# A change to a kernel

A Trainium2 kernel in Tile for eight cores. Each change is traced through the code before it is run; then its result is given, and at the end why.

## The inputs

From the reference program:

~~~python
kernel_name = 'mk_decoder_postln_d1_seqx_r2_634e94'
~~~

The reference program's inputs, by name, type and shape, before any split over the cores:

~~~text
x: bfloat16 [2, 2048, 512]
ctx_1024: bfloat16 [2, 77, 512]
L0_attn_qkv_w: bfloat16 [512, 1536]
L0_attn_qkv_b: bfloat16 [1536]
L0_attn_proj_w: bfloat16 [512, 512]
L0_attn_proj_b: bfloat16 [512]
L0_xattn_Wq: bfloat16 [512, 512]
L0_xattn_Wk: bfloat16 [512, 512]
L0_xattn_Wv: bfloat16 [512, 512]
L0_xattn_Wo: bfloat16 [512, 512]
L0_xattn_bo: bfloat16 [512]
L0_xattn_gx: bfloat16 [512]
L0_xattn_bx: bfloat16 [512]
L0_xattn_gl: bfloat16 [512]
L0_xattn_bl: bfloat16 [512]
L0_ffn_router_w: bfloat16 [8, 512]
L0_ffn_w1: bfloat16 [8, 512, 2048]
L0_ffn_b1: bfloat16 [8, 2048]
L0_ffn_w2: bfloat16 [8, 2048, 512]
L0_ffn_b2: bfloat16 [8, 512]
~~~

## The kernel

This version passes the check below. Parts that the changes do not touch are left out, as marked.

~~~python
import numpy as np
import ml_dtypes
import concourse.bass as bass
import concourse.mybir as mybir
from concourse.kernels.custom_comms.mesh import tile_mesh_allgather_device, tile_mesh_alltoall_device
F32, BF, F16, I32 = mybir.dt.float32, mybir.dt.bfloat16, mybir.dt.float16, mybir.dt.int32
ACT = mybir.ActivationFunctionType
OP = mybir.AluOpType
AX = mybir.AxisListType
SYNC = mybir.DependencyInfo(mybir.DependencyClass.Sync, mybir.DependencyReason.DATA)
GROUPS = [list(range(8))]
ALL = ("core_a", "core_b", "hbm")
EPS = 1e-5
SHIFT = 45.0
W = 516
CAP = 768
NB = CAP // 128
CAPA = 384
NA = CAPA // 128
NK = 3
def input_shard_spec():
    return {
        "x": ("core_a", None, None),
        "ctx_1024": ("core_a", None, None),
        "L0_ffn_w1": (ALL, None, None),
        "L0_ffn_b1": (ALL, None),
        "L0_ffn_w2": (ALL, None, None),
        "L0_ffn_b2": (ALL, None),
    }
def kernel(tc, ins, outs):
    nc = tc.nc
    V, S, G, T = nc.vector, nc.scalar, nc.gpsimd, nc.tensor
# ... lines 33 to 37 left out
    def const(arr, name):
        return nc.inline_tensor(arr, name=name)
    eye = np.eye(128)
    c_idb = const(eye.astype(ml_dtypes.bfloat16), "c_idb")
# ... lines 42 to 53 left out
    c_cf = const(cfa, "c_cf")
    from contextlib import ExitStack
    with ExitStack() as es:
        P1 = es.enter_context(tc.sbuf_pool(name="p1", bufs=1))
        P2 = es.enter_context(tc.sbuf_pool(name="p2", bufs=2))
        PP = es.enter_context(tc.psum_pool(name="pp", bufs=1))
        ppool = ExitStack()
        PS = ppool.enter_context(tc.psum_pool(name="ps", bufs=1))
        DR = es.enter_context(tc.tile_pool(name="dr", bufs=1, space=bass.MemoryType.DRAM))
        xpool = ExitStack()
        PX = xpool.enter_context(tc.sbuf_pool(name="px", bufs=1))
        def ps_m(shape, dt=F32):
            return PP.tile(shape, dt, tag="m", bufs=2, name="ps_m")
        xin = []
        xsh = ins["x"][:, :, :].rearrange("o (q t p) d -> q p (o t) d", q=4, p=128)
        for q in range(4):
            xin.append(PX.tile([128, 4, 512], BF, tag=f"xin{q}", bufs=1, name=f"xin{q}"))
        nc.sync.dma_start(xin[0][:], xsh[0])
        idb = P1.tile([128, 128], BF, name="idb")
        nc.scalar.dma_start(idb[:], c_idb[:, :])
        wqkv = PX.tile([128, 3, 4, 128], BF, name="wqkv")
# ... lines 75 to 77 left out
        vq = PX.tile([2, 128], BF, name="vq")
# ... lines 79 to 81 left out
        cf = P1.tile([128, 11], F32, name="cf")
        nc.scalar.dma_start(cf[:], c_cf[bass.ds(pid, 1), :, :].rearrange("o p c -> (o p) c"))
        eid, io8 = cf[:, 0:1], cf[:, 1:9]
        vr = PX.tile([68, 128], BF, name="vr")
# ... lines 86 to 90 left out
        ones = P1.tile([128, 128], BF, name="ones")
        V.memset(ones[:], 1.0)
        wide = P1.tile([128, 512], BF, name="wide")
        V.memset(wide[:], 0.0)
        idh = P1.tile([128, 128], F16, name="idh")
        V.tensor_copy(idh[:], idb[:])
        bqk32 = P1.tile([128, 2], F32, name="bqk32")
        lnp = P1.tile([128, 4, 4], F32, name="lnp")
        b1 = P1.tile([128, 16], F32, name="b1")
        bvT = PX.tile([128, 4], BF, name="bvT")
        bpr = PX.tile([1, 512], BF, name="bpr")
        rw = P1.tile([128, 4, 8], BF, name="rw")
        def qk_bias():
            pt = ps_m([128, 2], BF)
            T.transpose(pt[:], vq[:], idb[0:2, 0:2])
            V.tensor_copy(bqk32[:], pt[:])
        def small_vectors():
            pt = ps_m([128, 68], BF)
            T.transpose(pt[:], vr[:], idb[0:68, 0:68])
            V.tensor_copy(lnp[:].rearrange("p a b -> p (a b)"), pt[:, 0:16])
            V.tensor_copy(b1[:], pt[:, 16:32])
            V.tensor_copy(bvT[:], pt[:, 64:68])
            V.tensor_copy(rw[:], pt[:, 32:64].rearrange("p (e k) -> p k e", k=4))
        xown = P1.tile([128, 4, 512], BF, name="xown")
        nc.sync.dma_start(xown[:], ins["x"][:, :, :].rearrange("o (q g p) d -> g p (o q) d", q=4, g=4)[bass.ds(g, 1)].rearrange("o p q d -> (o p) q d"))
        wp = P1.tile([128, 4, 512], BF, name="wp")
        nc.sync.dma_start(wp[:], ins["L0_attn_proj_w"][:, :].rearrange("(k p) n -> p k n", p=128))
        def row(name, key, n=512):
            t = P1.tile([1, n], BF, name=name)
            nc.sync.dma_start(t[:], ins[key][:].rearrange("(o n) -> o n", o=1))
            return t
        bp = row("bp", "L0_attn_proj_b")
        bo = row("bo", "L0_xattn_bo")
        b2 = P1.tile([1, 512], BF, name="b2")
        nc.sync.dma_start(b2[:], ins["L0_ffn_b2"][:, :])
        ctx = P1.tile([77, 512], BF, name="ctx")
        nc.sync.dma_start(ctx[:], ins["ctx_1024"][:, :, :].rearrange("o m d -> (o m) d"))
        def kmat(name, key):
            t = (PX if name in ("wk", "wv") else P1).tile([128, 4, 512], BF, name=name)
            nc.sync.dma_start(t[:], ins[key][:, :].rearrange("(k p) n -> p k n", p=128))
            return t
        wk, wv = kmat("wk", "L0_xattn_Wk"), kmat("wv", "L0_xattn_Wv")
        wq, wo = kmat("wq", "L0_xattn_Wq"), kmat("wo", "L0_xattn_Wo")
        cb = P1.tile([128, 3, 128], BF, name="cb")
# ... lines 135 to 137 left out
        w1 = P1.tile([128, 4, 2048], BF, name="w1")
        w2 = P1.tile([128, 16, 512], BF, name="w2")
        def newton_rsqrt(vv, n, tag):
            p = vv.shape[0]
            y = P2.tile([p, n], F32, name="nt_y" + tag)
            t = P2.tile([p, n], F32, name="nt_t" + tag)
            V.tensor_scalar(y[:].bitcast(I32), vv.bitcast(I32), -0.5, 1597463007.0, op0=OP.mult, op1=OP.add)
            for _ in range(3):
                V.tensor_tensor(t[:], y[:], y[:], op=OP.mult)
                V.scalar_tensor_tensor(t[:], t[:], -0.5, vv, op0=OP.mult, op1=OP.mult)
                V.scalar_tensor_tensor(y[:], t[:], 1.5, y[:], op0=OP.add, op1=OP.mult)
            return y
        def stats(src, p, tag):
            st = P2.tile([p, 6], F32, name="st" + tag)
            mv = P2.tile([p, 2], F32, name="mv" + tag)
            V.bn_stats(st[:], src)
            V.bn_aggr(mv[:], st[:])
            return mv
        euler = P1.tile([128, 8], F32, name="euler")
        V.memset(euler[:], float(np.e))
        mhalf = P1.tile([128, 2], F32, name="mhalf")
        V.memset(mhalf[:], -0.5)
        def rs_pair(mv, p, tag):
            vv = P2.tile([p, 2], F32, name="vv" + tag)
            rs = P2.tile([p, 2], F32, name="rs" + tag)
            V.tensor_scalar(vv[:, 0:1], mv[:, 1:2], 1.0, EPS, op0=OP.mult, op1=OP.add)
            V.tensor_scalar(vv[:, 1:2], mv[:, 1:2], 1.0 + EPS, EPS * EPS, op0=OP.mult, op1=OP.add)
            G.tensor_tensor(rs[:], vv[:], mhalf[0:p], op=OP.pow)
            return rs
        qTs = [[P1.tile([128, 512], F16, name=f"qT{i}_{j}") for j in range(2)] for i in range(4)]
        kTs = [P1.tile([128, 512], F16, name=f"kT{i}") for i in range(4)]
        vs = [P1.tile([128, 4, 128], BF, name=f"v{i}") for i in range(4)]
        xTs = [PX.tile([128, 4, 512], BF, name=f"xT{i}") for i in range(4)]
        def proj_q(i):
            p = ps_m([128, 512])
            for k in range(4):
                T.matmul(p[:], wqkv[:, 0, k], xTs[i][:, k], start=(k == 0), stop=(k == 3))
            for j in range(2):
                V.tensor_scalar(qTs[i][j][:], p[:], bqk32[:, 0:1], cf[:, 9 + j : 10 + j], op0=OP.add, op1=OP.mult)
        def proj_k(i):
            p = ps_m([128, 512])
            for k in range(4):
                T.matmul(p[:], wqkv[:, 1, k], xTs[i][:, k], start=(k == 0), stop=(k == 3))
            V.tensor_scalar(kTs[i][:], p[:], bqk32[:, 1:2], None, op0=OP.add)
        def x_transpose(i, t2):
            pt = ps_m([128, 4, 256], BF)
            for t in range(2):
                for k in range(4):
                    T.transpose(pt[:, k, t * 128 : (t + 1) * 128], xin[i][:, t2 * 2 + t, k * 128 : (k + 1) * 128], idb[:])
            V.tensor_copy(xTs[i][:, :, t2 * 256 : (t2 + 1) * 256], pt[:])
        def proj_v(i):
            p = ps_m([128, 4, 128])
            for t in range(4):
                for k in range(4):
                    T.matmul(p[:, t], xTs[i][:, k, t * 128 : (t + 1) * 128], wqkv[:, 2, k], start=(k == 0), stop=(k == 3))
            V.tensor_copy(vs[i][:], p[:])
        def qkv(i):
            x_transpose(i, 0)
            yield 1
            x_transpose(i, 1)
            yield 1
            proj_k(i)
            yield 1
            proj_v(i)
            yield 1
        def later_q(lo, hi):
            for i in range(lo, hi):
                proj_q(i)
                yield 1
        class Fill:
            def __init__(self):
                self.q, self.now, self.due, self.pe, self.scale = [], 0, None, True, 1
            def add(self, gen, delay=0, pe=True):
                self.q.append((self.now + delay, pe, gen))
            def step(self, pe=True):
                self.now += 1
                ran = False
                while self.q:
                    start, first_pe, gen = self.q[0]
                    if self.due is None:
                        due, need = start, first_pe
                    else:
                        due, need = self.due, self.pe
                    if self.now < due or (need and not pe):
                        break
                    ran = True
                    try:
                        v = next(gen)
                        v = v if isinstance(v, int) else v[0]
                        self.due, self.pe = self.now + abs(v) * self.scale, v > 0
                    except StopIteration:
                        self.q.pop(0)
                        self.due = None
                return ran
            def drain(self):
                while self.q:
                    self.step()
        fill, fill2 = Fill(), Fill()
        scores, probs, acc = {}, {}, {}
        chk = P1.tile([128, 96], F32, name="chk")
        def warm(n):
            w = PS.tile([128, 512], F32, tag="s", bufs=2, name="warm")
            for _ in range(n):
                T.matmul(w[:], ones[:], wide[:], start=True, stop=True)
        negmax, sel4 = {}, []
        def row_max(r):
            if not sel4:
                t = PX.tile([8, 8, 128], BF, name="sel4")
                V.tensor_copy(t[:], idb[0:8, 0:8].unsqueeze(2).broadcast_to([8, 8, 128]))
                sel4.append(t)
            nmx = PX.tile([128, 4, 4], BF, name="nmx")
            for qt in range(4):
                for hp in range(2):
                    for h in range(2):
                        r0 = h * 64
                        m2 = P2.tile([128, 2], F32, name="m2")
                        for half in range(2):
                            s = PS.tile([128, 2, 512], F32, tag="s", bufs=2, name="s")
                            for j in range(2):
                                T.matmul(s[:, j], qTs[r][hp][r0 : r0 + 64, qt * 128 : qt * 128 + 128], kTs[half * 2 + j][r0 : r0 + 64, :], start=True, stop=True)
                            V.tensor_reduce(m2[:, half : half + 1], s[:].rearrange("p a b -> p (a b)"), op=OP.max, axis=AX.X)
                        m1 = P2.tile([128, 1], F32, name="m1")
                        V.tensor_reduce(m1[:], m2[:], op=OP.max, axis=AX.X)
                        V.tensor_scalar(nmx[:, qt, hp * 2 + h : hp * 2 + h + 1], m1[:], -1.0, None, op0=OP.mult)
            pt = ps_m([4, 512], BF)
            for qt in range(4):
                T.transpose(pt[:, qt * 128 : qt * 128 + 128], nmx[:, qt], idb[:])
            nmT = PX.tile([4, 512], BF, name="nmT", bufs=2)
            V.tensor_copy(nmT[:], pt[:])
            negmax[r] = nmT
        def s_mm(r, kc, hp):
            s = PS.tile([128, 2, 512], F32, tag="s", bufs=2, name="s")
            kb, kk = kc // 4, (kc % 4) * 128
            for h in range(2):
                r0 = h * 64
                T.matmul(s[:, h], kTs[kb][r0 : r0 + 64, kk : kk + 128], qTs[r][hp][r0 : r0 + 64, :], start=True, stop=r not in negmax)
                if r in negmax:
                    T.matmul(s[:, h], sel4[0][0:4, hp * 2 + h], negmax[r][:], start=False, stop=True)
            scores[r, kc, hp] = s
        def s_exp(r, kc, hp):
            pt = PX.tile([128, 2, 512], BF, name="pt", bufs=6)
            S.activation(pt[:], scores.pop((r, kc, hp))[:], ACT.Exp, bias=0.0 if r in negmax else -SHIFT, scale=float(32 ** -0.5))
            probs[r, kc, hp] = pt
        def av_mm(r, kc, quiet=False):
            if kc == 0:
                acc[r] = (PP.tile([128, 512], F32, name="o"), PP.tile([128, 512], F32, name="sm"))
            o, sm = acc[r]
            pts = [probs.pop((r, kc, hp)) for hp in range(2)]
            for w in range(2):
                for h in range(4):
                    r0 = h * 32
                    lhs = vs[kc // 4][:, kc % 4, r0 : r0 + 32] if w == 0 else ones[:, 0:32]
                    T.matmul((o if w == 0 else sm)[r0 : r0 + 32, :], lhs, pts[h % 2][:, h // 2], start=(kc == 0), stop=(kc == 15), tile_position=(0, r0))
            if quiet and 0 < kc < 15:
                T.matmul(sm[0:32, 0:256], wide[:, 0:32], pts[0][:, 0, 0:256], start=False, stop=False, tile_position=(0, 0))
        def finish(r):
            o, sm = acc.pop(r)
            if r < 3:
                ob = PX.tile([128, 512], F32, name="ob")
                V.tensor_copy(ob[:], o[:])
            else:
                ob = o
            tr = PX.tile([128, 512], F32, name="tr")
# ... lines 301 to 303 left out
            rx = PX.tile([128, 512], F32, name="rx")
            V.tensor_copy(rx[:].rearrange("p (j i) -> p j i", i=32), rq.unsqueeze(2).broadcast_to([128, 16, 32]))
            rc = PX.tile([128, 512], F32, name="rc")
            V.transpose(rc[:], rx[:])
            snd = P2.tile([128, 2, 4, 128], BF, name="snd")
            V.tensor_tensor(snd[:, 0].rearrange("p a b -> p (a b)"), ob[:], rc[:], op=OP.mult)
            V.tensor_copy(snd[:, 1], snd[:, 0])
            return snd[:].rearrange("p b q t -> p (b q) t")
        def attention(on_round):
            seq = [(r, kc) for r in range(4) for kc in range(16)]
            s_mm(0, 0, 0)
            s_mm(0, 0, 1)
            proj_v(0)
            ran = True
            for i, (r, kc) in enumerate(seq):
                for hp in range(2):
                    s_exp(r, kc, hp)
                    if hp == 0 and i > 0:
                        av_mm(*seq[i - 1], quiet=not ran)
                        ran = False
                        if kc == 0:
                            on_round(r - 1, finish(r - 1))
                    ran |= fill.step(pe=hp == 0 or i > 13)
                    ran |= fill2.step()
                    if i + 1 < len(seq):
                        s_mm(*seq[i + 1], hp)
            av_mm(3, 15)
            while fill2.q:
                fill2.step()
        KT = P1.tile([128, 4, 77], BF, name="KT")
        Vc = P1.tile([77, 8, 65], BF, name="Vc")
        wqs = P1.tile([128, 4, 512], BF, name="wqs")
        xpb = P1.tile([128, 4, 512], F32, name="xpb")
        bob = P1.tile([128, 512], F32, name="bob")
        bqc = P1.tile([128, 4], F32, name="bqc")
        def setup():
            small_vectors()
            mv = stats(ctx[:], 77, "c")
            vv = P2.tile([77, 1], F32, name="vvc")
            V.tensor_scalar(vv[:], mv[:, 1:2], 1.0, EPS, op0=OP.mult, op1=OP.add)
            rsc = P2.tile([77, 1], F32, name="rsc")
            G.tensor_tensor(rsc[:], vv[:], mhalf[0:77, 0:1], op=OP.pow)
            blb = PX.tile([128, 4], BF, name="blb")
# ... lines 347 to 350 left out
            cn = PX.tile([77, 512], BF, name="cn")
# ... lines 352 to 356 left out
            cT = PX.tile([128, 4, 77], BF, name="cT")
# ... lines 358 to 376 left out
            p = ps_m([128, 512])
            T.matmul(p[:], ones[0:1, :], bpr[:], start=True, stop=True)
            for r in range(4):
                V.tensor_tensor(xpb[:, r], p[:], xown[:, r], op=OP.add)
            p = ps_m([128, 512])
            T.matmul(p[:], ones[0:1, :], bo[:], start=True, stop=True)
            V.tensor_copy(bob[:], p[:])
            yield 2
# ... lines 385 to 390 left out
        evs = P1.tile([128, 4, 8], F32, name="evs")
        agx = DR.tile([4, 8, 128, W], F16, name="agx")
        agf = DR.tile([4, 8, 128, 512], BF, name="agf")
        fins = [P1.tile([128, 512], BF, name=f"fin{r}") for r in range(4)]
        def phase2(r, rcv, safe=False):
            rsel = P2.tile([128, 4, 128], BF, name="rsel")
# ... lines 397 to 403 left out
            res = P2.tile([128, 512], F32, name="res", bufs=1)
# ... lines 405 to 407 left out
            z = P2.tile([128, 512], BF, name="z", bufs=1)
            V.tensor_scalar(z[:], res[:], mv[:, 0:1], rs[:, 1:2], op0=OP.subtract, op1=OP.mult)
            x1 = P2.tile([128, 512], F32, name="x1", bufs=1)
# ... lines 411 to 416 left out
            lT = P2.tile([128, 4, 128], BF, name="lT", bufs=1)
# ... lines 418 to 425 left out
            QT = P2.tile([128, 4, 128], BF, name="QT", bufs=1)
# ... lines 427 to 429 left out
            if r == 3 and not safe:
                ready = P2.tile([1, 1], F32, name="exp_ready")
                S.activation(ready[:], mhalf[0:1, 0:1], ACT.Exp)
            pe = P2.tile([77, 2, 4, 128], BF, name="pe", bufs=1)
            sx = [ps_m([77, 4, 128]) for _ in range(2)]
            if safe:
                xmT = []
                for par in range(2):
                    sq = PS.tile([128, 4, 77], F32, tag="s", bufs=2, name="sq")
                    for m in range(4):
                        T.matmul(sq[:, m], QT[64 * par : 64 * par + 64, m], KT[64 * par : 64 * par + 64, m], start=True, stop=True)
                    mq = P2.tile([128, 4], F32, name="mq")
                    V.tensor_reduce(mq[:], sq[:], op=OP.max, axis=AX.X)
                    mn = P2.tile([128, 4], BF, name="mn")
                    V.tensor_scalar(mn[:], mq[:], -1.0, None, op0=OP.mult)
                    st = PS.tile([4, 128], BF, tag="s", bufs=2, name="sqt")
                    T.transpose(st[:], mn[:], idb[:])
                    t = PX.tile([4, 128], BF, name="xmT", bufs=2)
                    V.tensor_copy(t[:], st[:])
                    xmT.append(t)
            for m in range(4):
                for par in range(2):
                    T.matmul(sx[par][:, m], KT[64 * par : 64 * par + 64, m], QT[64 * par : 64 * par + 64, m], start=True, stop=not safe)
                    if safe:
                        T.matmul(sx[par][:, m], sel4[0][0:4, m, 0:77], xmT[par][:], start=False, stop=True)
            yield -1, 0, 0.55
            for par in range(2):
                S.activation(pe[:, par], sx[par][:], ACT.Exp, scale=0.125)
            yield 3, 1.3, 0
            an = P2.tile([128, 4, 2, 64], BF, name="an", bufs=1)
            for par in range(2):
                pa = ps_m([128, 4, 65])
                for m in range(4):
                    T.matmul(pa[:, m], pe[:, par, m], Vc[:, 2 * m + par], start=True, stop=True)
                rx8 = chk[:, 64 + r * 8 + par * 4 : 68 + r * 8 + par * 4]
                V.reciprocal(rx8, pa[:, :, 64])
# ... lines 466 to 470 left out
            aT = P2.tile([128, 4, 128], BF, name="aT", bufs=1)
# ... lines 472 to 478 left out
            res2 = P2.tile([128, 512], F32, name="res2", bufs=1)
# ... lines 480 to 482 left out
            xx = P2.tile([128, W], F16, name="xx")
# ... lines 484 to 490 left out
            xr = P2.tile([128, 4, 128], F16, name="xr", bufs=1)
# ... lines 492 to 496 left out
            nm = P2.tile([128, 1], F32, name="nm")
            V.tensor_reduce(nm[:], lg[:], op=OP.max, axis=AX.X)
            nn = P2.tile([128, 1], F32, name="nn")
            V.tensor_scalar(nn[:], nm[:], -1.0, None, op0=OP.mult)
            eq = P2.tile([128, 8], F32, name="eq")
            V.tensor_scalar(eq[:], lg[:], nm[:], None, op0=OP.is_ge)
            V.tensor_tensor(eq[:], eq[:], io8, op=OP.mult)
            ev = P2.tile([128, 1], F32, name="ev")
# ... lines 505 to 508 left out
            el = P2.tile([128, 8], F32, name="el")
            se = P2.tile([128, 1], F32, name="se")
            if r > 1 and not safe:
                V.tensor_scalar(el[:], lg[:], nn[:], None, op0=OP.add)
                ex = P2.tile([128, 8], F32, name="ex")
                G.tensor_tensor(ex[:], euler[:], el[:], op=OP.pow)
                V.tensor_reduce(se[:], ex[:], op=OP.add, axis=AX.X)
            else:
                S.activation(el[:], lg[:], ACT.Exp, bias=nn[:], accum_out=se[:])
            V.reciprocal(se[:], se[:])
            V.tensor_copy(xx[:, 512:513], se[:])
            V.memset(xx[:, 513:W], 0.0)
            tile_mesh_allgather_device(tc, agx[r], xx[:], "R p f -> S R p f", replica_groups=GROUPS, stream="x")
            if r == 1 and not safe:
                fill2.add(route_a(), 4)
                fill2.add(early_slots(), 26)
        onesf = P1.tile([128, 32], F32, name="onesf")
        V.memset(onesf[:], 1.0)
        agrows = agx[:].rearrange("r R p w -> (r R p) w")
        doneA = P1.tile([128, 32], BF, name="doneA")
        V.memset(doneA[:], 0.0)
        blocks = {}
        def flat(ap):
            return ap.rearrange("p (b r g) -> p r b g", b=2, r=4)
        def natural(ap, r=4):
            return ap.rearrange("p (r b g) -> p r b g", r=r, b=2)
        def rank(mk, n, pos, base, tag, pool):
            pp = ps_m([128, 2, n])
            T.matmul(pp[:, 0], tri, mk, start=True, stop=True)
            T.matmul(pp[:, 1], ones[:], mk, start=True, stop=True)
            tot = pool.tile([128, n + 1], F32, name="tot" + tag)
            if base is None:
                V.memset(tot[:, 0:1], -1.0)
                base = -1.0
            else:
                V.tensor_copy(tot[:, 0:1], base)
            V.tensor_tensor_scan(tot[:, 1 : n + 1], onesf[:, 0:n], pp[:, 1], base, op0=OP.mult, op1=OP.add)
            V.tensor_tensor(pos, pp[:, 0], tot[:, 0:n], op=OP.add)
            return tot[:, n : n + 1]
        def split(pos, n, tag, pool):
            posi = pool.tile([128, 2, n], I32, name="posi" + tag)
            V.tensor_copy(posi[:, 0], pos)
            V.tensor_scalar(posi[:, 1], posi[:, 0], 127, None, op0=OP.bitwise_and)
            lob = pool.tile([128, n], BF, name="lob" + tag)
            V.tensor_copy(lob[:], posi[:, 1])
            hi = pool.tile([128, n], F32, name="hi" + tag)
            V.tensor_tensor(hi[:], pos, lob[:], op=OP.subtract)
            return lob, hi
        def one_hot(oh, lob):
            n = lob.shape[1]
            V.tensor_tensor(oh, io.unsqueeze(1).broadcast_to([128, n, 128]), lob.unsqueeze(2).broadcast_to([128, n, 128]), op=OP.is_equal)
        def tables(rhs, hi, mk, c0, hs):
            n = mk.shape[1]
            for i, h in enumerate(hs):
                V.scalar_tensor_tensor(rhs[:, :, 3, i], hi, 128.0 * h, mk, op0=OP.is_equal, op1=OP.mult)
            for c in range(3):
                V.tensor_tensor(rhs[:, :, c], rhs[:, :, 3], tabP[:, c, c0 : c0 + n].unsqueeze(2).broadcast_to([128, n, len(hs)]), op=OP.mult)
        def indices(oh, rhs, nb, names, tag, pool, extra=0, kept=None, counts=None):
            nt = rhs.shape[2]
# ... lines 568 to 571 left out
            ixf = pool.tile([128, nt, nb], F32, name="ixf" + tag)
            V.tensor_copy(ixf[:].rearrange("p c h -> p (c h)"), ip[:])
            gii = P1.tile([128, nb], I32, name="gii" + tag)
            V.scalar_tensor_tensor(gii[:], ixf[:, 0], 128.0, ixf[:, 1], op0=OP.mult, op1=OP.add)
            for b, nm in enumerate(names):
                xg = (P1 if tag == "a" else pool).tile([128, W], F16, name="xg" + nm)
                G.indirect_dma_start(xg[:], None, agrows, bass.IndirectOffsetOnAxis(gii[:, b : b + 1], 0))
                blocks[nm] = dict(xg=xg, b=b, kept=None if kept is None else ixf[:, 4, b : b + 1])
            oi = pool.tile([128, nb], F32, name="oi" + tag)
            V.scalar_tensor_tensor(oi[:], ixf[:, 2], 128.0, ixf[:, 1], op0=OP.mult, op1=OP.add)
            ep = pool.tile([128, nb], F32, name="ep" + tag)
            V.tensor_scalar(ep[:], ixf[:, 3], -8192.0, 8192.0, op0=OP.mult, op1=OP.add)
            oii = pool.tile([128, nb + extra], I32, name="oii" + tag)
# ... lines 585 to 588 left out
            oall = P1.tile([128, 8, nb + extra], I32, name="oall" + tag)
            tile_mesh_allgather_device(tc, oall[:], oii[:], "R p f -> S p R f", replica_groups=GROUPS, stream="e")
            for nm in names:
                blocks[nm]["oall"] = oall
            return oall
        def route_a():
            mk = PX.tile([128, 16], BF, name="mka")
            V.tensor_scalar(mk[:], evs[:, 0:2].rearrange("p r R -> p (r R)"), eid, None, op0=OP.is_equal)
            yield 1
            pos = PX.tile([128, 16], F32, name="posa")
# ... lines 599 to 602 left out
            rhs = PX.tile([128, 16, 4, NA], BF, name="rhsa")
            tables(rhs, hi[:], mk[:], 0, range(NA))
            oh = PX.tile([128, 16, 128], BF, tag="xin0", bufs=1, name="oha")
# ... lines 606 to 608 left out
            yield 2
            indices(oh, rhs, NA, [f"A{b}" for b in range(NA)], "a", PX)
            yield 1
        cnt = P1.tile([128, NK], F32, name="cnt")
        nk = P1.tile([128, 32], F32, name="nk")
        def route_b(pool):
            mk = pool.tile([128, 32], BF, name="mkb")
            V.tensor_scalar(mk[:, 0:24], evs[:, 0:3].rearrange("p r R -> p (r R)"), eid, None, op0=OP.is_equal)
            V.tensor_tensor(mk[:, 0:24], mk[:, 0:24], doneA[:, 0:24], op=OP.subtract)
            yield 1, 2.5, 0
            pos = pool.tile([128, 32], F32, name="posb")
            end = rank(mk[:, 0:24], 24, pos[:, 0:24], None, "e", pool)
            base = pool.tile([128, 1], F32, name="base")
            V.tensor_scalar(base[:], end, 255.0, None, op0=OP.max)
            lob, hi = split(pos[:, 0:24], 24, "e", pool)
            rhs = pool.tile([128, 24, 4, 2], BF, name="rhse")
            tables(rhs, hi[:], mk[:, 0:24], 0, (0, 1))
            oh = pool.tile([128, 32, 128], BF, name="ohb")
            for b0 in range(0, 24, 4):
                yield 1, 0, 0
                one_hot(oh[:, b0 : b0 + 4], lob[:, b0 : b0 + 4])
            yield 1, 0, 0
            indices(oh[:, 0:24], rhs, 2, ["E0", "E1"], "e", pool)
            yield 1, 0, 0.8
            mT = pool.tile([128, 4, 256], F16, name="mT2")
            for j in range(2):
                to_slots(blocks[f"E{j}"]["xg"], mT, j)
            mTs["E0"] = mT
            yield 1, 0, 0.6
            rhl = pool.tile([128, 32, 5, 2], BF, name="rhsl")
            tables(rhl[:, 0:24], hi[:], mk[:, 0:24], 0, (2, 3))
            t2 = pool.tile([128, 96], F32, name="t2")
            V.tensor_scalar(t2[:], chk[:], 1e-30, None, op0=OP.is_ge)
            yield "late"
            m2 = pool.tile([128, 32], BF, name="m2")
            V.tensor_scalar(mk[:, 24:32], evs[:, 3], eid, None, op0=OP.is_equal)
            V.tensor_scalar(flat(m2[:]), evs[:].rearrange("p r (b g) -> p r b g", b=2), eid, None, op0=OP.is_equal)
            yield 1, 0.4, 0
            rank(mk[:, 24:32], 8, pos[:, 24:32], base[:], "l", pool)
            lobl, hil = split(pos[:, 24:32], 8, "l", pool)
            posf = pool.tile([128, 32], F32, name="posf")
            rank(m2[:], 32, posf[:], None, "f", pool)
            one_hot(oh[:, 24:32], lobl[:])
            kept = pool.tile([128, 32], BF, name="kept")
            V.tensor_scalar(natural(kept[:]), flat(posf[:]), float(CAP), None, op0=OP.is_lt)
            tables(rhl[:, 24:32], hil[:], mk[:, 24:32], 24, (2, 3))
            V.tensor_tensor(rhl[:, :, 4], rhl[:, :, 3], kept[:].unsqueeze(2).broadcast_to([128, 32, 2]), op=OP.mult)
            def counts():
                V.scalar_tensor_tensor(t2[:], chk[:], 1e26, t2[:], op0=OP.is_le, op1=OP.mult)
                V.tensor_reduce(cnt[:, 0:1], t2[:], op=OP.add, axis=AX.X)
                V.tensor_scalar(nk[:], evs[:].rearrange("p r R -> p (r R)"), eid, None, op0=OP.is_equal)
                V.scalar_tensor_tensor(nk[:], kept[:], 0.0, nk[:], op0=OP.is_equal, op1=OP.mult)
                t1 = pool.tile([128, 32], F32, name="t1b")
                V.tensor_reduce(t1[:], rhl[:, :, 3], op=OP.add, axis=AX.X)
                V.tensor_tensor(t1[:], nk[:], t1[:], op=OP.is_gt)
                V.tensor_reduce(cnt[:, 1:2], t1[:], op=OP.add, axis=AX.X)
                t3 = pool.tile([128, 32], F32, name="t3b")
                V.tensor_tensor(t3[:], kept[:], mk[:], op=OP.mult)
                V.scalar_tensor_tensor(t3[:], pos[:], 512.0, t3[:], op0=OP.is_ge, op1=OP.mult)
                V.tensor_reduce(cnt[:, 2:3], t3[:], op=OP.add, axis=AX.X)
            yield 1, 3.6, 0.2
            late["oall"] = indices(oh, rhl, 2, ["L0", "L1"], "l", pool, NK, True, counts)
            yield 1, 4.0, 2.0
            for j in range(2):
                mT = pool.tile([128, 4, 128], F16, name=f"mTl{j}")
                to_slots(blocks[f"L{j}"]["xg"], mT, 0)
                mTs[f"L{j}"] = mT
            yield 1, 0, 0.6
        def route_all(pool):
            m2 = pool.tile([128, 32], BF, name="m2r")
            mk = pool.tile([128, 32], BF, name="mkr")
            V.tensor_scalar(mk[:], evs[:].rearrange("p r R -> p (r R)"), eid, None, op0=OP.is_equal)
            V.tensor_copy(flat(m2[:]), natural(mk[:]))
            posf = pool.tile([128, 32], F32, name="posfr")
            rank(m2[:], 32, posf[:], None, "r", pool)
            pos = pool.tile([128, 32], F32, name="posr")
            V.tensor_copy(natural(pos[:]), flat(posf[:]))
            lob, hi = split(pos[:], 32, "r", pool)
            rhs = pool.tile([128, 32, 4, NB], BF, name="rhsr")
            tables(rhs, hi[:], mk[:], 0, range(NB))
            oh = pool.tile([128, 32, 128], BF, name="ohr")
            one_hot(oh[:], lob[:])
            indices(oh, rhs, NB, [f"R{b}" for b in range(NB)], "r", pool)
        late = {}
        def to_slots(xg, mT, j):
            pt = ps_m([128, 4, 128], F16)
            for k in range(4):
                T.transpose(pt[:, k], xg[:, k * 128 : (k + 1) * 128], idh[:])
            V.tensor_copy(mT[:, :, j * 128 : (j + 1) * 128], pt[:])
        def ffn_in(mT, hT, n):
            cut = 4 if n < 256 else 2
            for f in range(16):
                ph = PS.tile([128, 512], F32, tag="s", bufs=4, name="ph")
                for k in range(4):
                    T.matmul(ph[:, 0:n], w1[:, k, f * 128 : (f + 1) * 128], mT[:, k], start=(k == 0), stop=(k == 3))
                    if k % cut == cut - 1 and k < 3:
                        yield cut * (n / 1950 + 0.017)
                S.activation(hT[:, f], ph[:, 0:n], ACT.Gelu, bias=b1[:, f : f + 1])
                yield cut * (n / 1950 + 0.017)
        def ffn_out(hT, j, tag):
            py = PP.tile([128, 512], F32, tag=tag, name="py" + tag)
            T.matmul(py[:], ones[0:1, :], b2[:], start=True, stop=False)
            for f in range(16):
                T.matmul(py[:], hT[:, f, j * 128 : (j + 1) * 128], w2[:, f], start=False, stop=(f == 15))
                if f % 2 and f < 15:
                    yield 0.53
            return py
        def finish_rows(py, blk):
            xg = blk["xg"]
            pr = P2.tile([128, 1], F32, name="pr")
            if blk["kept"] is None:
                V.tensor_copy(pr[:], xg[:, 512:513])
            else:
                V.tensor_tensor(pr[:], xg[:, 512:513], blk["kept"], op=OP.mult)
            yield 0
            zz = P2.tile([128, 512], F32, name="zz")
            V.scalar_tensor_tensor(zz[:], py[:], pr[:], xg[:, 0:512], op0=OP.mult, op1=OP.add)
            yield 0.5
            mv = stats(zz[:], 128, "m")
            vv = P2.tile([128, 1], F32, name="vvm")
            V.tensor_scalar(vv[:], mv[:, 1:2], 1.0, EPS, op0=OP.mult, op1=OP.add)
            rs = P2.tile([128, 1], F32, name="rsm")
            G.tensor_tensor(rs[:], vv[:], mhalf[:, 0:1], op=OP.pow)
            yield 1.3
            ro = PM.tile([128, 512], BF, name="ro", bufs=3)
            V.tensor_scalar(ro[:], zz[:], mv[:, 0:1], rs[:, 0:1], op0=OP.subtract, op1=OP.mult)
            return ro
        pool_q, mTs = [], {}
        groups = set()
        def scatter(idx, src, group):
            sc = G.indirect_dma_start(out_flat, bass.IndirectOffsetOnAxis(idx, 0), src, None, bounds_check=4095, oob_is_err=False).ins
            if group in groups:
                tc.declare_no_dep(sc, group=group, reason="rows of different tokens differ")
            groups.add(group)
            tc.add_to_no_dep_group(group, sc)
        def send(blk, ro, group, now):
            yr = PM.tile([128, 8, 512], BF, name="yr", bufs=3)
            def go():
                tile_mesh_allgather_device(tc, yr[:], ro[:], "R p f -> S p R f", replica_groups=GROUPS, stream="y")
            def row(R):
                return lambda: scatter(blk["oall"][:, R, blk["b"] : blk["b"] + 1], yr[:, R], group)
            pool_q.append((now + 0.7, 0.1, go))
            for R in range(8):
                pool_q.append((now + 6.0, 0.96, row(R)))
        clock = dict(t=0.0, pool=0.0)
        def pump(everything=False):
            while pool_q and (everything or max(pool_q[0][0], clock["pool"]) <= clock["t"]):
                ready, cost, fn = pool_q.pop(0)
                clock["pool"] = max(clock["pool"], ready) + cost
                fn()
        def tick(us):
            clock["t"] += us
            pump()
        def experts(names, group):
            def start(g):
                mT = mTs.get(g[0])
                if mT is None:
                    mT = PM.tile([128, 4, 128 * len(g)], F16, name=f"mT{len(g)}", bufs=2)
                    for j, nm in enumerate(g):
                        to_slots(blocks[nm]["xg"], mT, j)
                    yield 0.3 * len(g)
                hT = PM.tile([128, 16, 128 * len(g)], BF, name=f"hT{len(g)}", bufs=2)
                yield from ffn_in(mT, hT, 128 * len(g))
                return hT
            pend = []
            def drain(us):
                for p in list(pend):
                    p[1] -= us
                    while p[1] <= 0:
                        try:
                            p[1] += next(p[0]) + 1e-6
                        except StopIteration as e:
                            send(p[2], e.value, group, clock["t"])
                            pend.remove(p)
                            break
            def body():
                nxt, n = None, 0
                for i, g in enumerate(names):
                    while nxt is None and g[0] not in mTs and g[0] not in blocks:
                        yield None
                    hT = yield from (nxt or start(g))
                    nxt = None
                    if i + 1 < len(names) and names[i + 1][0] in mTs:
                        nxt = start(names[i + 1])
                        for _ in range(3):
                            c = next(nxt)
                            yield c
                    for j, nm in enumerate(g):
                        py = yield from ffn_out(hT, j, ("o", "sm")[n % 2])
                        n += 1
                        yield 0.5
                        pend.append([finish_rows(py, blocks[nm]), 0.2, blocks[nm]])
            for c in body():
                yield c
                drain(c or 0.3)
            while pend:
                yield 0.3
                drain(0.3)
        def store_round(r):
            yd = PM.tile([128, 8, 512], BF, name="yd", bufs=2)
            tile_mesh_allgather_device(tc, yd[:], fins[r][:], "R p f -> S p R f", replica_groups=GROUPS, stream="f")
            for b in range(2):
                nc.sync.dma_start(out_flat[b * 2048 + r * 512 : b * 2048 + r * 512 + 512, :].rearrange("(g p) d -> p g d", p=128), yd[:, b * 4 : b * 4 + 4])
        def drop_rows():
            nka = PM.tile([128, 8, 32], F32, name="nka")
            tile_mesh_allgather_device(tc, nka[:], nk[:], "R p f -> S p R f", replica_groups=GROUPS, stream="e")
            sm = PM.tile([128, 32], F32, name="nks")
            V.tensor_reduce(sm[:], nka[:].rearrange("p R c -> p c R"), op=OP.add, axis=AX.X)
            V.tensor_scalar(sm[:], sm[:], -8192.0, 8192.0, op0=OP.mult, op1=OP.add)
            rw_ = PM.tile([128, 32], F32, name="rows")
            V.scalar_tensor_tensor(rw_[:], tabP[:, 2], 128.0, tabP[:, 1], op0=OP.mult, op1=OP.add)
            ri = PM.tile([128, 32], I32, name="rowi")
            V.tensor_tensor(ri[:], sm[:], rw_[:], op=OP.add)
            for r in range(4):
                yd = PM.tile([128, 8, 512], BF, name="yd", bufs=2)
                tile_mesh_allgather_device(tc, yd[:], fins[r][:], "R p f -> S p R f", replica_groups=GROUPS, stream="f")
                for R in range(8):
                    scatter(ri[:, r * 8 + R : r * 8 + R + 1], yd[:, R], "drop")
        def redo_code():
            pf = P1.tile([128, 8, NK], BF, name="pf")
            V.tensor_copy(pf[:], late["oall"][:, :, 2 : 2 + NK])
            pk = ps_m([128, 8, NK])
            T.matmul(pk[:], ones[:], pf[:], start=True, stop=True)
            fl = P1.tile([1, 3, 8], F32, name="fl")
            V.tensor_scalar(fl[:, 0], pk[0:1, :, 0], 128.0 * 96, 4.0, op0=OP.is_lt, op1=OP.mult)
            V.tensor_scalar(fl[:, 1], pk[0:1, :, 1], 0.0, None, op0=OP.is_gt)
            V.tensor_scalar(fl[:, 2], pk[0:1, :, 2], 0.0, 2.0, op0=OP.is_gt, op1=OP.mult)
            for i in (1, 2):
                V.tensor_tensor(fl[:, 0], fl[:, 0], fl[:, i], op=OP.add)
            cm = P1.tile([1, 1], F32, name="cm")
            V.tensor_reduce(cm[:], fl[:, 0], op=OP.max, axis=AX.X)
            ci = P1.tile([1, 1], I32, name="ci")
            V.tensor_copy(ci[:], cm[:])
            return ci
        def run(gen):
            for _ in gen:
                pass
        def redo_all():
            for r in range(4):
                row_max(r)
                for kc in range(16):
                    for hp in range(2):
                        s_mm(r, kc, hp)
                        s_exp(r, kc, hp)
                    av_mm(r, kc)
                rcv = P2.tile([128, 8, 128], BF, name="rcv")
                tile_mesh_alltoall_device(tc, rcv[:], finish(r), replica_groups=GROUPS, stream="a")
                run(phase2(r, rcv, safe=True))
        def redo_moe():
            for r in range(4):
                store_round(r)
            route_all(PM)
            run(experts([[f"R{b}"] for b in range(NB)], "redo"))
            pump(True)
        def merge(crit, work):
            due = 0.0
            for v in crit:
                if isinstance(v, str):
                    continue
                _, lat, pe = v
                tick(pe)
                due = max(due, clock["t"] + lat)
                while clock["t"] < due:
                    c = next(work, None)
                    tick(due - clock["t"] if c is None else c)
        def on_round(r, snd):
            rcv = P2.tile([128, 8, 128], BF, name="rcv")
            tile_mesh_alltoall_device(tc, rcv[:], snd, replica_groups=GROUPS, stream="a")
            if r == 0:
                nc.sync.dma_start(w1[:], ins["L0_ffn_w1"][:, :, :].rearrange("o (k p) f -> p (o k) f", p=128))
                nc.sync.dma_start(w2[:], ins["L0_ffn_w2"][:, :, :].rearrange("o (k p) d -> p (o k) d", p=128))
            fill.add(phase2(r, rcv), 7, pe=False)
        ET = mybir.EngineType
        with tc.manual_schedule(engines={ET.PE, ET.Activation, ET.DVE, ET.Pool}):
            warm(8)
            for t2 in range(2):
                x_transpose(0, t2)
            warm(4)
            qk_bias()
            proj_k(0)
            proj_q(0)
            for i in range(1, 4):
                fill.add(qkv(i))
            mTa = [P1.tile([128, 4, 128], F16, name=f"mTa{b}") for b in range(NA)]
            def early_slots():
                for b in range(NA):
                    pt = ps_m([128, 4, 128], F16)
                    xg = blocks[f"A{b}"]["xg"]
                    for k in range(4):
                        T.transpose(pt[:, k], xg[:, k * 128 : (k + 1) * 128], idh[:])
                    V.tensor_copy(mTa[b][:], pt[:])
                    yield 2
            fill.add(later_q(1, 2))
            fill.add(later_q(2, 4), 33)
            fill2.add(setup(), 18)
            attention(on_round)
            assert not fill2.q
            rcv = P2.tile([128, 8, 128], BF, name="rcv")
            tile_mesh_alltoall_device(tc, rcv[:], finish(3), replica_groups=GROUPS, stream="a")
            xpool.close()
            ppool.close()
            PS = ppool.enter_context(tc.psum_pool(name="pt", bufs=1))
            mpool = ExitStack()
            PM = mpool.enter_context(tc.sbuf_pool(name="pm", bufs=1, reuse_waits="tile"))
            mTs.update((f"A{b}", mTa[b]) for b in range(NA))
            def chain():
                yield 1, 4.2, 0
                for _, _, gen in fill.q:
                    yield from gen
                late_gen = route_b(PM)
                next(late_gen)
                yield 1, 3.5, 0
                next(late_gen)
                yield 1, 1.5, 0.1
                pieces = {0: 2, 3: 1, 5: 3, 8: 1, 10: 1, 12: 1}
                for k, v in enumerate(phase2(3, rcv)):
                    for _ in range(pieces.get(k, 0)):
                        w = next(late_gen)
                        v = v if isinstance(w, str) else (v[0], v[1], v[2] + w[2])
                    yield v
                yield 1, 4.2, 0
                yield from late_gen
            work = experts([["A0"], ["A1"], ["A2"], ["E0", "E1"], ["L0"], ["L1"]], "scatter")
            merge(chain(), work)
            for k, c in enumerate(work):
                tick(c)
                if k == 12:
                    ci = redo_code()
            pump(True)
            mpool.close()
        ppool.close()
        code = nc.values_load(ci[:], min_val=0, max_val=7)
        with tc.If(code > 0):
            with tc.If(code < 2) as few:
                with tc.sbuf_pool(name="pf", bufs=1) as PM:
                    drop_rows()
            with few.Else():
                with tc.If(code > 3):
                    with tc.sbuf_pool(name="pa", bufs=1) as PX, tc.psum_pool(name="pv", bufs=1) as PS:
                        redo_all()
                with tc.sbuf_pool(name="pg", bufs=1) as PM, tc.psum_pool(name="pw", bufs=1) as PS:
                    redo_moe()
~~~

## The check

Each version is built for the chip and then run in the instruction-level simulator with its race detector on. The run must end, and the outputs must be finite and agree with the reference within bounds. A version can fail by a data race, a semaphore race, a deadlock, NaN or inf, wrong values, a read of memory that it has not written, or a refusal by the build. The simulator fills memory that was never written with NaN and refuses most reads of bytes that still belong to an earlier tile. Tile gives a tile its slot at its first write; tiles of one tag take their slots in the order in which the code first writes them, while other ready work may be reordered; a deadlock over slots is found when the kernel is built.

## Change 1, to the kernel above

~~~diff
--- before.py
+++ after.py
@@ -643,7 +643,7 @@
             m2 = pool.tile([128, 32], BF, name="m2")
             V.tensor_scalar(mk[:, 24:32], evs[:, 3], eid, None, op0=OP.is_equal)
             V.tensor_scalar(flat(m2[:]), evs[:].rearrange("p r (b g) -> p r b g", b=2), eid, None, op0=OP.is_equal)
-            yield 1, 0.4, 0
+            yield 1, 0.3, 0
             rank(mk[:, 24:32], 8, pos[:, 24:32], base[:], "l", pool)
             lobl, hil = split(pos[:, 24:32], 8, "l", pool)
             posf = pool.tile([128, 32], F32, name="posf")
@@ -720,7 +720,6 @@
                 V.tensor_copy(pr[:], xg[:, 512:513])
             else:
                 V.tensor_tensor(pr[:], xg[:, 512:513], blk["kept"], op=OP.mult)
-            yield 0
             zz = P2.tile([128, 512], F32, name="zz")
             V.scalar_tensor_tensor(zz[:], py[:], pr[:], xg[:, 0:512], op0=OP.mult, op1=OP.add)
             yield 0.5
@@ -750,9 +749,9 @@
             pool_q.append((now + 0.7, 0.1, go))
             for R in range(8):
                 pool_q.append((now + 6.0, 0.96, row(R)))
-        clock = dict(t=0.0, pool=0.0)
+        clock = dict(t=0.0, pool=0.0, free=0.0, next=1e9, hold=False)
         def pump(everything=False):
-            while pool_q and (everything or max(pool_q[0][0], clock["pool"]) <= clock["t"]):
+            while pool_q and not clock["hold"] and (everything or max(pool_q[0][0], clock["pool"]) <= clock["t"]):
                 ready, cost, fn = pool_q.pop(0)
                 clock["pool"] = max(clock["pool"], ready) + cost
                 fn()
@@ -774,13 +773,13 @@
             def drain(us):
                 for p in list(pend):
                     p[1] -= us
-                    while p[1] <= 0:
+                    if p[1] <= 0 and clock["free"] <= clock["t"] <= clock["next"] - 0.3:
                         try:
-                            p[1] += next(p[0]) + 1e-6
+                            p[1] = next(p[0])
                         except StopIteration as e:
                             send(p[2], e.value, group, clock["t"])
                             pend.remove(p)
-                            break
+                        break
             def body():
                 nxt, n = None, 0
                 for i, g in enumerate(names):
@@ -868,9 +867,12 @@
                 _, lat, pe = v
                 tick(pe)
                 due = max(due, clock["t"] + lat)
+                clock["free"] = clock["t"] + (lat if lat > 2 else 0.6 * lat)
+                clock["next"] = due
                 while clock["t"] < due:
                     c = next(work, None)
                     tick(due - clock["t"] if c is None else c)
+            clock["free"], clock["next"] = 0.0, 1e9
         def on_round(r, snd):
             rcv = P2.tile([128, 8, 128], BF, name="rcv")
             tile_mesh_alltoall_device(tc, rcv[:], snd, replica_groups=GROUPS, stream="a")
@@ -920,14 +922,21 @@
                 yield 1, 3.5, 0
                 next(late_gen)
                 yield 1, 1.5, 0.1
-                pieces = {0: 2, 3: 1, 5: 3, 8: 1, 10: 1, 12: 1}
+                pieces = {0: 2, 3: 1, 5: 3, 8: 1, 13: 1}
                 for k, v in enumerate(phase2(3, rcv)):
                     for _ in range(pieces.get(k, 0)):
                         w = next(late_gen)
                         v = v if isinstance(w, str) else (v[0], v[1], v[2] + w[2])
                     yield v
-                yield 1, 4.2, 0
-                yield from late_gen
+                yield 1, 0.2, 0
+                clock["hold"] = True
+                w = next(late_gen)
+                yield 1, 4.0, 0
+                for w in late_gen:
+                    if "L1" in blocks:
+                        clock["hold"] = False
+                    if not isinstance(w, str):
+                        yield w
             work = experts([["A0"], ["A1"], ["A2"], ["E0", "E1"], ["L0"], ["L1"]], "scatter")
             merge(chain(), work)
             for k, c in enumerate(work):
~~~

### Trace

1. Hunks in order.
 - `route_b`: `yield 1, 0.4, 0` becomes `0.3`, a build-time latency figure.
 - `finish_rows`: the `yield 0` between `pr` and `zz` goes.
 - `clock` gains `free`, `next`, `hold`; `pump` stops while `hold` is set.
 - `drain`: one step of one pending block per call, and only inside a window of `clock["t"]`. It touches the order of readers of `py` (PSUM tags `o`, `sm`, one slot each) and of `zz`, `pr`, `rsm` (two slots) and `ro` (three).
 - `merge` sets the window per chain item and resets it at its end.
 - `chain`: `pieces` changes, the 4.2 wait becomes 0.2 plus 4.0 around `next(late_gen)`, and `hold` spans part of `late_gen`.

2. The latency figure. `merge` unpacks `_, lat, pe = v` and uses them only to decide what is issued when: how much of `work` goes between chain items, the window of `drain` and the clock that `pump` reads. No tile, shape or index depends on 0.3 against 0.4, so this alters order only.

3. The removed `yield 0`. `pr` and `zz` are now issued back to back on VectorE, and `zz` takes `pr[:]` as a per-partition scalar. The Trainium skill's vector engine page warns that a same-engine read-after-write of a [P,1] scalar is stale without a semaphore. Is there one? `pr` is a Tile tile written by `V.tensor_copy` or `V.tensor_tensor` and read by `scalar_tensor_tensor`; Tile tracks that dependency and emits the wait. The yield issued no instruction and was no fence. Closed.

4. `pieces`, counting `route_b`'s yields. y1 follows `mk`. y2 to y7 precede the six `one_hot` calls, and y8 follows the loop. y9 follows `indices` for E, y10 follows `to_slots` for E, y11 is "late". y12 follows `m2`, y13 the late rank, y14 the L indices, y15 the L slots. `chain` takes y1 and y2 itself. The old pieces sum to 9, reaching y11. The new ones are 2+1+3+1+1 = 8, reaching y10, and the explicit `w = next(late_gen)` takes y11. So the late part still starts after "late", following all of `phase2(3, rcv)`.

5. Does `phase2` have an item with k = 13? Part of it is left out, so the count is unknown. If not, the explicit call takes y10, and the loop meets the string, which `if not isinstance(w, str)` skips. Either way `evs[:, 3]` is read after phase2 has been issued in full. `t2` reads `chk` later than before, which only adds already issued writers. Both branches keep the data order.

6. Can `experts` reach `["E0", "E1"]` between y9 and y10? Then `E0` is in `blocks` but not in `mTs`, and `start` would ask for its own `mT2` with `bufs=2`, under the same tag as `route_b`'s `mT2`. Work per A block: `ffn_in` takes 16 × 4 × (128/1950 + 0.017) = 5.3, and `ffn_out` 7 × 0.53 + 0.5 = 4.2, so 9.5. Three blocks make about 28.5. The chain reaches y10 after 4.2, any rest of `fill.q`, 3.5, 1.5 and most of phase2. Most of phase2's yields are left out, so the margin cannot be computed. The shift is from item 10 to item 13.

7. `hold`. It is set before y11 and cleared when "L1" is in `blocks`. `indices(..., ["L0", "L1"], ...)` fills that before y14, so the loop clears it at y14 on every path. `pump(True)` runs after the merge with `hold` false, so no scatter is lost. FIFO order of `pool_q` is kept: each `go` precedes its eight `row` calls.

8. Does the hold starve `ro` or `yr`? Both have three slots. The fourth `ro` (E0) needs the first `go` issued. By step 6 E0's finish comes at roughly 28.5 + 9.5 + 4.2, about 42 work units. The late section lasts about 0.2 + 4.0 + 0.3 + 3.6 + 4.0 plus the engine terms. `clock["pool"]` advances from `ready` times, so held entries catch up at once on release. The order `go` before reuse appears kept.

9. The window. With lat > 2, `free` equals `t + lat`, so where that is also `due`, no drain can satisfy `t <= next - 0.3`. With lat ≤ 2 the window runs from 0.6 lat to lat - 0.3 and is non-empty for lat ≥ 0.75. For 1.3 it is 0.78 to 1.0; for 1.5, 0.9 to 1.2; for 2.0, 1.2 to 1.7. Work steps are 0.33 or 0.53, so some windows are missed. Does that break a slot?

10. `py` reuse: A0 takes `o`, A1 `sm`, A2 `o`, E0 `sm`, E1 `o`. A2's bias matmul waits for A0's `zz`. A0 ends at about 9.5 and A2's `ffn_out` starts at about 19 + 5.3 = 24.3. If no window is hit between, PE waits for a VectorE read queued after chain operations that need PE: a cycle. Phase2's many items fall in that interval, among them `yield 3, 1.3, 0`; one hit is enough to release A0's `py`.

11. `zz` reuse with two slots. A third block's first step before the first block's `ro` would make VectorE wait on its own later instruction. This needs three pending blocks; with A0 as the first, it would have to miss the last of its three steps until A2 has ended, about 28.5. Step two comes 0.5 after step one and step three 1.3 later. `p[1] -= us` runs for the first pending block even outside windows, so A0 is ready at each later window. Three hits over phase2 and the chain items around it suffice, and `pend` order favours A0.

12. The late section gives no window: 4.0, 0.3, 3.6 and 4.0 all close it. A1 and A2 may be pending together there; two `zz` slots hold two blocks. E0's `ffn_out` needs A1's `zz`, at about 38. E1's needs A2's, at about 42. The merge end resets with `clock["free"], clock["next"] = 0.0, 1e9`, so draining is free from there, at around that point or before. Afterwards each block gets its three steps well within the 4.2 of an `ffn_out`.

13. The tail: `while pend: yield 0.3; drain(0.3)` ends, since the window is open after the merge. `redo_code` at k = 12 reads `late["oall"]`, set at y14 inside the merge. No new operand, dtype or tile is added, so no new engine rule or space question arises.

14. Weighing. No data is reordered against its dependencies, and Tile orders each moved access. The riskiest change is the delayed read of `py` and `zz` in `drain`, which could deadlock over slots if phase2's windows were mostly missed. The deciding latencies are left out. The reset after `merge` and the preference for the oldest block close what the printed lines show. The forecast is a pass, with deadlock as the main alternative.

Verdict before the run: it passes the check (chance of passing: 64 in 100).

### Result

The version deadlocked.

~~~text
concourse.bass_interp.DeadlockException: Deadlock detected!
Tile zz_3178 (needed by I-3179, InstTensorScalarPtr from kernel.py::724) is waiting for a slot of tag 'zz' (without tag= or offset=, a tile's tag is its name) of pool 'p2' (bufs=2); all of that tag's slots are held by zz_2892, zz_3168.
Tile pyo_3236 (needed by I-3237, InstMatmult from kernel.py::710) is waiting for a slot of tag 'o' of pool 'pp' (bufs=1); all of that tag's slots are held by pyo_2927.
If the tiles on a line above must be live at the same time, raise bufs= for their tag or give some of them another tag.
Core 0, ins I-3188, InstBNStats from kernel.py::153 deadlocked waiting for instruction I-3179, InstTensorScalarPtr from kernel.py::724 to start in instruction I-3188
Core 0, ins I-3189, InstBNStatsAggregate from kernel.py::154 deadlocked waiting for instruction I-3188, InstBNStats from kernel.py::153 to complete in instruction I-3189
Core 0, ins I-3191, InstTensorScalarPtr from kernel.py::728 deadlocked waiting for instruction I-3189, InstBNStatsAggregate from kernel.py::154 to complete in instruction I-3191
Core 0, ins I-3193, InstTensorTensor from kernel.py::730 deadlocked waiting for instruction I-3191, InstTensorScalarPtr from kernel.py::728 to complete in instruction I-3193
Core 0, ins I-3199, InstTensorScalarPtr from kernel.py::733 deadlocked waiting for instruction I-3191, InstTensorScalarPtr from kernel.py::728 to start in instruction I-3199
Core 0, ins I-3205, InstBNStats from kernel.py::153 deadlocked waiting for instruction I-3179, InstTensorScalarPtr from kernel.py::724 to complete in instruction I-3205
Core 0, ins I-3205, InstBNStats from kernel.py::153 deadlocked waiting for instruction I-3199, InstTensorScalarPtr from kernel.py::733 to start in instruction I-3205
Core 0, ins I-3205, InstBNStats from kernel.py::153 deadlocked waiting for instruction I-3188, InstBNStats from kernel.py::153 to start in instruction I-3205
[cut]
~~~

## Trying a fix

The cut message holds `zz` in zz_2892 and zz_3168, while I-3179 wants zz_3178. I-3199, line 733, waits only for I-3191 to start, so its `rs` is ready: likely it is the oldest block's `ro`, freeing zz_2892 but queued behind I-3179. Step 11 relied on oldest-first order. But `p[1] = next(p[0])` leaves the oldest ineligible for 0.5, then 1.3, and the one-step-per-call `drain` then starts the second and third blocks. The window, `if p[1] <= 0 and clock["free"] ...`, let three blocks collect. pyo_3236 waits on pyo_2927, likely the `py` that I-3179 should read. A repair must leave at most one block pending before each `ffn_out`. That bounds `zz`, `mvm`, `rsm`, and releases the `py` two back; `bufs=3` for `zz` would leave those open.

~~~diff
--- before.py
+++ after.py
@@ -781,4 +781,12 @@
                             pend.remove(p)
                         break
+            def settle():
+                while len(pend) > 1:
+                    p = pend[0]
+                    try:
+                        next(p[0])
+                    except StopIteration as e:
+                        send(p[2], e.value, group, clock["t"])
+                        pend.remove(p)
             def body():
                 nxt, n = None, 0
@@ -794,4 +802,5 @@
                             yield c
                     for j, nm in enumerate(g):
+                        settle()
                         py = yield from ffn_out(hT, j, ("o", "sm")[n % 2])
                         n += 1
~~~

At most two blocks are ever pending, so a third `zz` follows the first block's `ro`, and each `py` is read before its tag is reused. The forced steps need only instructions already issued. The remaining risk is `hold`: E0's `ro` is the fourth of three slots and needs A0's `go`. A0 is now sent by about 24 units and E0 ends near 42, so that order should hold. Left-out latencies keep some doubt. Chance of passing: 82 in 100.

The patched version passed the check.

The run confirms that `settle` before each `ffn_out` cures the fault for the check; it was not run on a chip. It does not confirm which blocks met, nor the 24 and 42 units, which rest partly on left-out latencies. It orders a little more than the slots need. They ask for the `zz` step of the block two back only before any VectorE work that needs PE work behind the next `ffn_out`'s first matmul, and for the oldest block's `ro` only before the third block's `zz`; so the "must" in the try was too strict. It also gives up part of the change: a forced step ignores the window and the pauses. The redo path also uses `experts`, so it is covered.

## Why change 1 failed

The rule comes from the code and the message: `manual_schedule` keeps VectorE in issue order, and a tile's slot is freed after its last access, so a tile's first write must not stand in VectorE's order ahead of the VectorE access that frees its slot. The same cycle can run through two engines, where the freeing access is queued behind, or depends on, work that waits for that write. Before the change, `while p[1] <= 0` with `p[1] += ...` and no window usually finished a block before the next one ended.

On a chip. The build stops while the instructions are being ordered, so no program exists and nothing reaches a chip.

The trace in hindsight. Steps 11 and 12 went wrong. Step 11 named the failing order, then closed it with "`pend` order favours A0". The order favours a block only while its `p[1] <= 0`, and calls come about every 0.3 to 0.53, so younger blocks step in while it rests.

Step 12 counted two pending blocks and trusted the reset after `merge`. An open window is when the interleaving is freest, so the reset closes nothing. By its own figures the late latencies sum to 11.9 with no window, room for more than one `ffn_out` of 4.2. Nothing printed in the failing version bounds `pend` at two; `settle` does so in the patched version.

The old loop finished a block in about 0.2 + 0.5 + 1.3 = 2.0, and the trace did not weigh that loss. Step 14's appeal to the oldest block fails likewise. Which three blocks met is not shown.

To carry over. When a change delays or gates the draining of pending generators that hold rotating slots, find the line that bounds how many are open at once against `bufs`. Check also whether a younger one can take its first write while the oldest rests between steps.
